# A change to a kernel

A Trainium2 kernel in Tile. Each change is traced through the code before it is run; then its result is given, and at the end why.

## The kernel

This version passes the check below.

~~~python
from contextlib import ExitStack
import concourse.bass as bass
import concourse.tile as tile
from concourse import bass_isa, mybir
from concourse._compat import with_exitstack
F32 = mybir.dt.float32
F16 = mybir.dt.float16
BF = mybir.dt.bfloat16
I32 = mybir.dt.int32
U8 = mybir.dt.uint8
AF = mybir.ActivationFunctionType
ALU = mybir.AluOpType
AX = mybir.AxisListType
PSUM = bass.MemoryType.PSUM
EXPO = 0x7F800000
XS = 64.0
TIE = 1.0 - 2.0 ** -22
RND = 2.0 ** 22
ORDER = (("h", 10), ("l1", 0), ("o", 7), ("v", 6), ("q", 2), ("g0", 8), ("l2", 7), ("d", 10), ("g1", 8), ("g2", 8), ("s", 3), ("x", 4))
BUFX = None
WENG = 0
FILL = 0.3
RAMP = 6.0
W0 = 0.2
D0 = 3.0
DSTEP = 0.3
NQ4 = 1
NPH = 1
PASSES = ((0, 0), (0, 1), (1, 0))
@with_exitstack
def tile_xattn_fp4_ffn(
    ctx: ExitStack,
    tc: tile.TileContext,
    x: bass.AP,
    cx: bass.AP,
    mask: bass.AP,
    Wq: bass.AP,
    bq: bass.AP,
    Wk: bass.AP,
    bk: bass.AP,
    Wv: bass.AP,
    bv: bass.AP,
    Wo: bass.AP,
    bo: bass.AP,
    w_gate: bass.AP,
    w_up: bass.AP,
    w_down: bass.AP,
    out: bass.AP,
):
    nc = tc.nc
    NB, S, D = x.shape
    KV = cx.shape[1]
    FF = w_gate.shape[0]
    H, DK, P, Q = 16, 32, 128, 16
    G = D // P
    NX = D // Q
    NH = FF // Q
    FC = FF // P
    ST = S // P
    CH = [(0, 512), (512, 512), (1024, 384)]
    PC = 10
    SCW = H * KV
    const = ctx.enter_context(tc.tile_pool(name="const", bufs=1))
    sm = ctx.enter_context(tc.tile_pool(name="sm", bufs=2))
    wk = ctx.enter_context(tc.tile_pool(name="wk", bufs=2))
    dram = ctx.enter_context(tc.tile_pool(name="dram", bufs=1, space=bass.MemoryType.DRAM))
    ps = ctx.enter_context(tc.tile_pool(name="ps", bufs=2, space=PSUM))
    BUFS = dict(BUFX) if BUFX else dict(
        x=4, xin=2, xhl=2, xT=2, qst=1, sc=1, pT=2, an=1, ahl=1, aT=2, xc=1, xqhl=1, xqT=2, sg=2, hh=2,
        ah=1, nqh=1, hqhl=1, hT=1, ax=1, nqx=1,
    )
    def buf(tag, shape, dt, name=None):
        return wk.tile([P] + list(shape), dt, tag=tag, name=name or tag, bufs=BUFS[tag])
    def small(n, name, dt=F32):
        return sm.tile([P, n], dt, tag=f"{name}_{n}", name=name)
    def pmm(n, name):
        return ps.tile([P, 512], F32, tag="mm", name=name)[:, :n]
    wqT = const.tile([P, 2 * G, D], F16, name="wqT")
    woT = const.tile([P, 2 * G, D], F16, name="woT")
    wgT = const.tile([P, 2 * G, FF], F16, name="wgT")
    wuT = const.tile([P, 2 * G, FF], F16, name="wuT")
    wdT = const.tile([P, 2 * FC, D], F16, name="wdT")
    cxf = cx.rearrange("b k d -> (b k) d")
    NK = NB * KV
    NCT = (NK + P - 1) // P
    def room(t, first, n):
        return t.rearrange("p a d -> p (a d)").bitcast(F32)[:, first * D : (first + n) * D].rearrange("p (i d) -> p i d", d=D)
    raw_k, raw_v, raw_c = room(wdT, 0, G), room(wdT, G, G), room(wdT, 2 * G, NCT)
    raw_q = room(woT, 0, G)
    raw_os = [buf("pT", [2, D], F32, "raw_o") for _ in range(G // 2)]
    flat_u = wuT.rearrange("p a d -> p (a d)")
    wkT = flat_u[:, : 2 * G * D].rearrange("p (a d) -> p a d", d=D)
    wvT = flat_u[:, 2 * G * D : 4 * G * D].rearrange("p (a d) -> p a d", d=D)
    cxT = flat_u[:, 4 * G * D : 4 * G * D + 2 * G * NCT * P].rearrange("p (a d) -> p a d", d=NCT * P)
    bq_sb = const.tile([P, G], F32, name="bq_sb")
    bk_sb = const.tile([P, G], F32, name="bk_sb")
    bo_sb = const.tile([P, D], F32, name="bo_sb")
    bv_sb = buf("an", [D], F32, "bv_sb")
    full = NK // P
    if NK % P:
        nc.gpsimd.memset(raw_c[:, full], 0.0)
        nc.sync.dma_start(raw_c[: NK % P, full], cxf[full * P :])
    for i in range(full):
        nc.sync.dma_start(raw_c[:, i], cxf[i * P : (i + 1) * P])
    nc.sync.dma_start(raw_k, Wk.rearrange("(i p) d -> p i d", p=P))
    nc.sync.dma_start(raw_v, Wv.rearrange("(i p) d -> p i d", p=P))
    nc.sync.dma_start(raw_q, Wq.rearrange("(i p) d -> p i d", p=P))
    nc.sync.dma_start(bq_sb, bq.rearrange("(g p) -> p g", p=P))
    nc.sync.dma_start(bk_sb, bk.rearrange("(g p) -> p g", p=P))
    nc.sync.dma_start(bv_sb, bv.partition_broadcast(P))
    for i in range(G // 2):
        nc.sync.dma_start(raw_os[i], Wo[2 * i * P : 2 * (i + 1) * P].rearrange("(i p) d -> p i d", p=P))
    nc.sync.dma_start(bo_sb, bo.partition_broadcast(P))
    phalf = const.tile([P, 1], F32, name="phalf")
    nhalf = const.tile([P, 1], F32, name="nhalf")
    nc.gpsimd.memset(phalf, 0.5)
    nc.gpsimd.memset(nhalf, -0.5)
    one2 = const.tile([2, P], F16, name="one2")
    nc.gpsimd.memset(one2, 1.0)
    sel = const.tile([P, 3 * P], F16, name="sel")
    nc.gpsimd.memset(sel, 1.0)
    nc.gpsimd.affine_select(
        out=sel, in_=sel, pattern=[[1, 3 * P]], compare_op=ALU.is_equal, fill=0.0, base=-P, channel_multiplier=-1
    )
    mval = const.tile([P, ST, KV], BF, name="mval")
    mu8 = buf("aT", [ST, KV], U8, "mu8")
    nc.sync.dma_start(mu8, mask.rearrange("a b (t p) k -> p (a b t) k", p=P))
    nc.vector.tensor_scalar(mval, mu8, 2.0 ** 101, -(2.0 ** 100), ALU.mult, ALU.add)
    def pow2(a, n, name):
        p = const.tile([P, n], F32, name=name + "_p")
        v = const.tile([P, n], F32, name=name + "_v")
        nc.vector.tensor_scalar(p.bitcast(I32), a.bitcast(I32), EXPO, None, ALU.bitwise_and)
        nc.vector.tensor_scalar(v.bitcast(I32), a.bitcast(I32), EXPO, EXPO, ALU.bitwise_and, ALU.bitwise_xor)
        return p, v
    def allmax(a, n, name):
        r = const.tile([P, n], F32, name=name + "_r")
        nc.gpsimd.partition_all_reduce(r, a, P, bass_isa.ReduceOp.max)
        nc.vector.tensor_scalar(r, r, 1e-30, None, ALU.max)
        return r
    def amax(o, src, axis=AX.X):
        nc.vector.tensor_reduce(out=o, in_=src, op=ALU.max, axis=axis, apply_absolute_value=True)
    def product(o, lhs, rhs, n, last=True):
        k = 0
        for c in range(n):
            for a, b in PASSES:
                nc.tensor.matmul(o, lhs(a, c), rhs(b, c), start=(k == 0), stop=(last and k == 3 * n - 1))
                k += 1
    def split(hl, src):
        nc.scalar.activation(hl[:, 0], src, AF.Copy)
        nc.vector.tensor_tensor(hl[:, 1], src, hl[:, 0], ALU.subtract)
    def flat(hl):
        return hl.rearrange("p a d -> p (a d)")
    def put(dst, raw, i, scale, tag, lo):
        hl = buf(tag, [2, D], F16, "whl")
        src = raw[:, i % raw.shape[1]]
        if lo is nc.vector:
            nc.scalar.activation(hl[:, 0], src, AF.Copy, scale=scale)
            lo.scalar_tensor_tensor(hl[:, 1], src, scale, hl[:, 0], ALU.mult, ALU.subtract)
        else:
            nc.scalar.activation(src, src, AF.Copy, scale=scale)
            nc.scalar.activation(hl[:, 0], src, AF.Copy)
            lo.tensor_tensor(hl[:, 1], src, hl[:, 0], ALU.subtract)
        nc.sync.dma_start_transpose(out=dst[:, :, i * P : (i + 1) * P], in_=flat(hl))
    wsum = const.tile([P, G], F32, name="wsum")
    for i in range(G):
        junk = buf("xc", [D], F32, "junk")
        nc.scalar.activation(junk, raw_q[:, i], AF.Square, accum_out=wsum[:, i : i + 1])
    mx5 = const.tile([P, 5], F32, name="mx5")
    for j, raw in ((3, raw_c), (0, raw_k), (1, raw_v), (2, raw_os[0]), (4, raw_os[1])):
        amax(mx5[:, j : j + 1], raw, AX.XY)
    mx4 = mx5[:, :4]
    nc.vector.tensor_tensor(mx5[:, 2:3], mx5[:, 2:3], mx5[:, 4:5], ALU.max)
    r4 = allmax(mx4, 4, "m4")
    p4, v4 = pow2(r4, 4, "m4")
    sc4 = const.tile([P, 4], F32, name="sc4")
    nc.vector.tensor_scalar(sc4, v4, 2.0 ** 13, None, ALU.mult)
    un4 = const.tile([P, 4], F32, name="un4")
    nc.vector.tensor_scalar(un4, p4, 2.0 ** -14, None, ALU.mult)
    un2 = const.tile([P, 2], F32, name="un2")
    nc.vector.tensor_scalar(un2, un4[:, 0:2], un4[:, 3:4], None, ALU.mult)
    tags = ("xqhl", "ahl", "xhl", "xT")
    work = [(cxT, raw_c, i, sc4[:, 3:4]) for i in range(NCT)]
    work += [(wkT, raw_k, i, sc4[:, 0:1]) for i in range(G)]
    work += [(wvT, raw_v, i, sc4[:, 1:2]) for i in range(G)]
    for k, w in enumerate(work):
        put(*w, tags[k % 4], nc.vector if k % 2 else nc.gpsimd)
    sq = const.tile([P, G], F32, name="sq")
    nc.vector.tensor_scalar(sq, wsum, 1e-36, None, ALU.max)
    nc.gpsimd.tensor_tensor(sq, sq, phalf.to_broadcast([P, G]), ALU.pow)
    ab = const.tile([P, G], F32, name="ab")
    nc.scalar.activation(ab, bq_sb, AF.Abs)
    nc.vector.scalar_tensor_tensor(sq, sq, 22.7, ab, ALU.mult, ALU.add)
    pq, vq = pow2(sq, G, "sq")
    sgw = const.tile([P, G], F32, name="sgw")
    nc.vector.tensor_scalar(sgw, vq, 2.0 ** 13 / XS, None, ALU.mult)
    bqs = const.tile([P, G], F32, name="bqs")
    nc.vector.scalar_tensor_tensor(bqs, vq, 2.0 ** 13, bq_sb, ALU.mult, ALU.mult)
    usg = const.tile([P, G], F32, name="usg")
    nc.vector.tensor_scalar(usg, pq, 2.0 ** -14, None, ALU.mult)
    for i in range(G):
        put(wqT, raw_q, i, sgw[:, i : i + 1], tags[i], nc.vector if i % 2 else nc.gpsimd)
    qd = dram.tile([G, P], F32, name="qd")
    nc.sync.dma_start(qd.rearrange("g p -> p g"), bqs)
    brow = buf("xin", [D], F32, "brow")
    nc.sync.dma_start(brow[0:1], qd.rearrange("(o g) p -> o (g p)", o=1))
    bqh = const.tile([2, D], F16, name="bqh")
    bql = buf("nqx", [D], F16, "bql")
    nc.scalar.activation(bqh[0:1], brow[0:1], AF.Copy)
    nc.vector.tensor_tensor(bql[0:1], brow[0:1], bqh[0:1], ALU.subtract)
    nc.sync.dma_start(bqh[1:2], bql[0:1])
    kf = buf("sc", [G, NK], F32, "kf")
    kmx = const.tile([P, 2], F32, name="kmx")
    for g in range(G):
        o = pmm(NK, "kps")
        product(o, lambda a, c: wkT[:, a * G + c, g * P : (g + 1) * P], lambda b, c: cxT[:, b * G + c, :NK], G)
        nc.scalar.activation(kf[:, g], o, AF.Identity, scale=un2[:, 0:1], bias=bk_sb[:, g : g + 1])
        nc.vector.tensor_scalar(kf[:, g], kf[:, g], usg[:, g : g + 1], None, ALU.mult)
    amax(kmx[:, 0:1], kf, AX.XY)
    vf = []
    vparts = const.tile([P, NB], F32, name="vparts")
    nc.gpsimd.memset(vparts, 0.0)
    for b in range(NB):
        o = pmm(D, "vps")
        product(o[:KV], lambda a, c: cxT[:, a * G + c, b * KV : (b + 1) * KV], lambda b_, c: wvT[:, b_ * G + c, :], G)
        t = buf("x", [D], F32, "vf")
        nc.vector.scalar_tensor_tensor(t[:KV], o[:KV], un2[:KV, 1:2], bv_sb[:KV], ALU.mult, ALU.add)
        amax(vparts[:KV, b : b + 1], t[:KV])
        vf.append(t)
    nc.vector.tensor_reduce(out=kmx[:, 1:2], in_=vparts, op=ALU.max, axis=AX.X)
    rk = allmax(kmx, 2, "kv")
    pk, vk = pow2(rk, 2, "kv")
    sck = const.tile([P, 2], F32, name="sck")
    nc.vector.tensor_scalar(sck, vk, 2.0 ** 13, None, ALU.mult)
    esc = const.tile([P, 1], F32, name="esc")
    nc.vector.tensor_scalar(esc, pk[:, 0:1], 2.0 ** -14 / DK ** 0.5, None, ALU.mult)
    cov = const.tile([P, 1], F32, name="cov")
    nc.vector.tensor_scalar(cov, pk[:, 1:2], 2.0 ** -14, None, ALU.mult)
    nc.vector.tensor_scalar(cov, cov, un4[:, 2:3], None, ALU.mult)
    khl = flat_u[:, : 2 * G * NK].rearrange("p (a g k) -> p a g k", a=2, g=G)
    kd = dram.tile([2, DK, 4, G, NK], F16, name="kd")
    for g in range(G):
        nc.scalar.activation(khl[:, 0, g], kf[:, g], AF.Copy, scale=sck[:, 0:1])
        nc.vector.scalar_tensor_tensor(khl[:, 1, g], kf[:, g], sck[:, 0:1], khl[:, 0, g], ALU.mult, ALU.subtract)
    for a in range(2):
        for i in range(4):
            nc.sync.dma_start(kd[a, :, i], khl[32 * i : 32 * i + 32, a])
    vd = dram.tile([NB, KV, 2, H, 33], F16, name="vd")
    for b in range(NB):
        o = 2 * G * D + b * 2 * H * 33
        vhl = flat_u[:, o : o + 2 * H * 33].rearrange("p (a h d) -> p a h d", a=2, h=H)
        nc.gpsimd.memset(vhl[:, 0], 1.0)
        nc.gpsimd.memset(vhl[:, 1], 0.0)
        v3 = vf[b].rearrange("p (h d) -> p h d", h=H)
        nc.scalar.activation(vhl[:KV, 0, :, :DK], v3[:KV], AF.Copy, scale=sck[:KV, 1:2])
        nc.vector.scalar_tensor_tensor(
            vhl[:KV, 1, :, :DK], v3[:KV], sck[:KV, 1:2], vhl[:KV, 0, :, :DK], ALU.mult, ALU.subtract
        )
        nc.sync.dma_start(vd[b], vhl[:KV])
    for i in range(G):
        put(woT, raw_os[i // 2], i, sc4[:, 2:3], tags[i], nc.vector if i % 2 else nc.gpsimd)
    CH0 = [(c * P) // KV for c in range(PC)]
    CH1 = [min(H - 1, (c * P + P - 1) // KV) for c in range(PC)]
    def batch(b):
        kst = wk.tile([96, H, KV], F16, tag="kst", name="kst", bufs=2)
        for s, a in enumerate((0, 0, 1)):
            nc.sync.dma_start(
                kst[32 * s : 32 * s + 32], kd[a, :, :, :, b * KV : (b + 1) * KV].rearrange("d i g k -> d (i g) k")
            )
        vt = buf("ah" if b else "sc", [2, H, 33], F16, "vt")
        nc.sync.dma_start(vt[:KV], vd[b])
        vb = wk.tile([P, 2, PC, 99], F16, tag="vblk", name="vblk", bufs=2)
        for c in range(PC):
            n = CH1[c] - CH0[c] + 1
            o = ps.tile([P, 512], F32, tag="sa", name="selps")[:, :198].rearrange("p (a e) -> p a e", a=2)
            for h in range(CH0[c], CH1[c] + 1):
                r = h * KV - c * P
                e = (h - CH0[c]) * 33
                for a in range(2):
                    nc.tensor.matmul(
                        o[:, a, e : e + 33],
                        sel[:KV, P - r : 2 * P - r],
                        vt[:KV, a, h],
                        start=True,
                        stop=True,
                        skip_group_check=True,
                    )
            nc.scalar.activation(vb[:, :, c, : n * 33], o[:, :, : n * 33], AF.Copy)
        return kst, vb
    def fp4(hl, src, rinv, nsh, nsl, nb, bg, a, nq, eng):
        blocks = "p (b j) -> p b j"
        s3 = src.rearrange(blocks, j=Q)
        nc.gpsimd.tensor_tensor(s3, s3, rinv.unsqueeze(2).to_broadcast([P, nb, Q]), ALU.mult)
        nc.scalar.activation(a, src, AF.Abs, scale=RND)
        nc.vector.scalar_tensor_tensor(src, a, 1.5 * RND, src, ALU.max, ALU.add)
        nq = nq.rearrange("p (j b) -> p j b", b=nb)
        nc.vector.scalar_tensor_tensor(
            nq.rearrange("p j b -> p b j"), a.rearrange(blocks, j=Q), 1.5 * RND, s3, ALU.max, ALU.subtract
        )
        for k, s in enumerate((nsh, nsl)):
            e = eng if k else nc.vector
            if bg == nb:
                o = hl[:, k].rearrange("p (j b) -> p j b", b=nb)
                e.tensor_tensor(o, nq, s.unsqueeze(1).to_broadcast([P, Q, nb]), ALU.mult)
            else:
                o = hl[:, k].rearrange("p (i j b) -> p i j b", j=Q, b=bg)
                s4 = s.rearrange("p (i b) -> p i b", b=bg).unsqueeze(2).to_broadcast([P, nb // bg, Q, bg])
                e.tensor_tensor(o, nq.rearrange("p j (i b) -> p i j b", b=bg), s4, ALU.mult)
    BX = P // Q
    nsc3 = const.tile([P, 3], F32, name="nsc3")
    cg = const.tile([P, 3], F32, name="cg")
    wam = [buf("sg", [G, NH], F32, "wam") for _ in range(2)] + [const.tile([P, G, NH], F32, name="wamd")]
    def weight_source(j, i):
        if j == 2:
            return w_down[i * P : (i + 1) * P]
        return (w_gate, w_up)[j].rearrange("(i p) d -> p i d", p=P)[:, :, i * P : (i + 1) * P]
    def weight_load(t, j, i):
        nc.sync.dma_start(t if j == 2 else t.rearrange("p (i d) -> p i d", d=P), weight_source(j, i))
        return t
    def block_max(t, j, i):
        amax(wam[j][:, i], t.rearrange("p (b j) -> p b j", j=Q))
    def weight_scale(j):
        m = const.tile([P, 1], F32, name=f"wm{j}")
        amax(m, wam[j], AX.XY)
        p, v = pow2(allmax(m, 1, f"wm{j}"), 1, f"wm{j}")
        nc.vector.tensor_scalar(nsc3[:, j : j + 1], v, -(2.0 ** 13), None, ALU.mult)
        nc.vector.tensor_scalar(cg[:, j : j + 1], p, 2.0 ** -14 / (XS if j < 2 else 1.0), None, ALU.mult)
    def block_scales(am, nsc):
        s = small(NH, "sh")
        nc.gpsimd.tensor_scalar(s, am, 1.0 / 6.0, 1e-12, ALU.mult, ALU.max)
        ri = small(NH, "rih")
        nc.vector.reciprocal(ri, s)
        nc.gpsimd.tensor_scalar(ri, ri, TIE, None, ALU.mult)
        nsc = nsc(s) if callable(nsc) else nsc
        sh = small(NH, "shh", BF)
        nc.gpsimd.tensor_scalar(sh, s, nsc, None, ALU.mult)
        sl = small(NH, "slh", F16)
        nc.vector.scalar_tensor_tensor(sl, s, nsc, sh, ALU.mult, ALU.subtract)
        return ri, sh, sl
    def weight_put(t, j, i):
        ri, sh, sl = block_scales(wam[j][:, i], nsc3[:, j : j + 1])
        hl = t.bitcast(F16).rearrange("p (a d) -> p a d", a=2)
        a, nq = buf("ah", [FF], BF, "wa"), buf("nqh", [FF], BF, "wnq")
        fp4(hl, t, ri, sh, sl, NH, NH if j == 2 else BX, a, nq, nc.gpsimd if i < WENG else nc.vector)
        if j == 2:
            nc.sync.dma_start_transpose(out=wdT[:, :, i * P : (i + 1) * P], in_=flat(hl))
        else:
            for k in range(2):
                o = (wgT, wuT)[j][:, k * G + i].rearrange("p (i r) -> p i r", r=P)
                nc.sync.dma_start_transpose(out=o, in_=hl[:, k])
    up_rooms = wdT.rearrange("p a d -> p (a d)").bitcast(F32)
    parts = {}
    def expand():
        for i in range(G):
            parts[0, i] = weight_load(buf(("hh", "hh", "hT", "hqhl")[i], [FF], F32, "wraw"), 0, i)
        for i in range(G):
            block_max(parts[0, i], 0, i)
        weight_scale(0)
        for i in range(G):
            weight_put(parts[0, i], 0, i)
        for i in range(G):
            parts[1, i] = weight_load(up_rooms[:, i * FF : (i + 1) * FF], 1, i)
        for i in range(G):
            block_max(parts[1, i], 1, i)
        weight_scale(1)
        for i in range(G):
            weight_put(parts[1, i], 1, i)
    def down_room(i, name):
        return weight_load(buf(("hT", "hqhl")[i % 2], [FF], F32, name), 2, i)
    tasks = [(W0, expand)]
    tasks += [(D0 + i * DSTEP, lambda i=i: block_max(down_room(i, "wmraw"), 2, i)) for i in range(G)]
    tasks += [(D0 + G * DSTEP, lambda: weight_scale(2))]
    tasks += [(D0 + (G + i) * DSTEP, lambda i=i: weight_put(down_room(i, "wraw"), 2, i)) for i in range(G)]
    q4s = [const.tile([P, H, 4, DK], F16, name=f"q4_{i}") for i in range(NQ4)]
    for q4 in q4s:
        nc.gpsimd.memset(q4[:, :, 3], 0.0)
    phs = [const.tile([P, 2, PC * P], F16, name=f"ph_{i}") for i in range(NPH)]
    for ph in phs:
        nc.gpsimd.memset(ph[:, :, SCW:], 0.0)
    tiles = {}
    keys = {}
    def rstd(t, k, f):
        st = small(6, "st" + k)
        nc.vector.bn_stats(st, t)
        mv = small(2, "mv" + k)
        nc.vector.bn_aggr(mv, st)
        ve = small(1, "ve" + k)
        nc.gpsimd.tensor_scalar(ve, mv[:, 1:2], 1e-5, None, ALU.add)
        r0 = small(1, "r0" + k)
        nc.gpsimd.tensor_tensor(r0, ve, nhalf, ALU.pow)
        e = small(1, "e" + k)
        nc.vector.tensor_scalar(e, ve, r0, r0, ALU.mult, ALU.mult)
        nc.vector.tensor_scalar(e, e, -0.5, 1.5, ALU.mult, ALU.add)
        rs = small(1, "rs" + k)
        nc.vector.tensor_scalar(rs, e, r0, f, ALU.mult, ALU.mult)
        return mv, rs
    def transposed(tag, hl, n):
        t = buf(tag, [n, P], F16)
        nc.sync.dma_start_transpose(out=t, in_=hl)
        return t
    def ln1(t):
        b, r = divmod(t, ST)
        T = tiles[t] = {}
        if r == 0:
            keys[b] = batch(b)
        xt = buf("xin", [D], F32)
        nc.sync.dma_start(xt, x[b, r * P : (r + 1) * P])
        mv, rs = rstd(xt, "1", XS)
        nb_ = small(1, "nb")
        nc.vector.tensor_scalar(nb_, mv[:, 0:1], rs, -1.0, ALU.mult, ALU.mult)
        nc.scalar.activation(xt, xt, AF.Identity, scale=rs, bias=nb_)
        hl = buf("xhl", [2, D], F16)
        split(hl, xt)
        T["xT"] = transposed("xT", flat(hl), 2 * G)
    def residual(t):
        b, r = divmod(t, ST)
        xt = tiles[t]["x"] = buf("x", [D], F32)
        nc.sync.dma_start(xt, x[b, r * P : (r + 1) * P])
        nc.gpsimd.tensor_tensor(xt, xt, bo_sb, ALU.add)
    def query(t):
        T = tiles[t]
        xT = T.pop("xT")
        o = pmm(D, "qps")
        product(o, lambda a, c: xT[:, a * G + c, :], lambda b_, c: wqT[:, b_ * G + c, :], G, last=False)
        nc.tensor.matmul(o, one2, bqh, start=False, stop=True)
        q3 = o.rearrange("p (h d) -> p h d", d=DK)
        q4 = q4s[t % NQ4]
        nc.scalar.activation(q4[:, :, 0:3:2], q3.unsqueeze(2).to_broadcast([P, H, 2, DK]), AF.Copy)
        nc.vector.tensor_tensor(q4[:, :, 1], q3, q4[:, :, 0], ALU.subtract)
        T["qT"] = transposed("qst", q4.rearrange("p h s d -> p (h s d)"), H)
    def scores(t):
        T = tiles[t]
        b, r = divmod(t, ST)
        qT = T.pop("qT")
        kst = keys[b][0]
        sc = buf("sc", [SCW], F32)
        for h0 in range(0, H, 6):
            n = min(6, H - h0)
            o = ps.tile([P, 512], F32, tag="sa", name="scps")[:, : n * KV]
            for i in range(n):
                g, j = divmod(h0 + i, 4)
                nc.tensor.matmul(
                    o[:, i * KV : (i + 1) * KV],
                    qT[:96, h0 + i, :],
                    kst[:, 4 * j + g, :],
                    start=True,
                    stop=True,
                    skip_group_check=True,
                )
            nc.vector.tensor_tensor(
                sc[:, h0 * KV : (h0 + n) * KV].rearrange("p (h k) -> p h k", k=KV),
                o.rearrange("p (h k) -> p h k", k=KV),
                mval[:, r, :].unsqueeze(1).to_broadcast([P, n, KV]),
                ALU.min,
            )
        s3 = sc.rearrange("p (h k) -> p h k", k=KV)
        mx = small(H, "mx")
        nc.vector.tensor_reduce(out=mx, in_=s3, op=ALU.max, axis=AX.X)
        nm = small(H, "nmx")
        nc.vector.tensor_scalar(nm, mx, esc, -1.0, ALU.mult, ALU.mult)
        for h in range(H):
            nc.scalar.activation(s3[:, h], s3[:, h], AF.Exp, scale=esc, bias=nm[:, h : h + 1])
        ph = phs[t % NPH]
        split(ph[:, :, :SCW], sc)
        T["pT"] = transposed("pT", flat(ph), 2 * PC)
    def values(t):
        T = tiles[t]
        vb = keys[t // ST][1]
        pT = T.pop("pT")
        an = buf("an", [D], F32)
        an3 = an.rearrange("p (h d) -> p h d", d=DK)
        for half in range(2):
            o = ps.tile([P, 512], F32, tag="sa", name="avps")[:, : 8 * 33]
            todo = []
            for c in range(PC):
                lo, hi = max(CH0[c], 8 * half), min(CH1[c], 8 * half + 7)
                if lo <= hi:
                    todo += [(c, lo, hi, a, b_) for a, b_ in PASSES]
            for k, (c, lo, hi, a, b_) in enumerate(todo):
                rows = min(P, SCW - c * P)
                nc.tensor.matmul(
                    o[:, (lo - 8 * half) * 33 : (hi + 1 - 8 * half) * 33],
                    pT[:rows, a * PC + c, :],
                    vb[:rows, b_, c, (lo - CH0[c]) * 33 : (hi + 1 - CH0[c]) * 33],
                    start=(k == 0),
                    stop=(k == len(todo) - 1),
                    skip_group_check=True,
                )
            o3 = o.rearrange("p (h e) -> p h e", e=33)
            rc = small(8, "rc")
            nc.vector.reciprocal(rc, o3[:, :, 32])
            nc.vector.tensor_tensor(
                an3[:, 8 * half : 8 * half + 8, :], o3[:, :, :DK], rc.unsqueeze(2).to_broadcast([P, 8, DK]), ALU.mult
            )
        hl = buf("ahl", [2, D], F16)
        split(hl, an)
        T["aT"] = transposed("aT", flat(hl), 2 * G)
    def outproj(t):
        T = tiles[t]
        aT = T.pop("aT")
        o = pmm(D, "ops")
        product(o, lambda a, c: aT[:, a * G + c, :], lambda b_, c: woT[:, b_ * G + c, :], G)
        nc.vector.scalar_tensor_tensor(T["x"], o, cov, T["x"], ALU.mult, ALU.add)
    def ln2(t):
        T = tiles[t]
        mv, r6 = rstd(T["x"], "2", 1.0 / 6.0)
        nm = small(1, "nm")
        nc.vector.tensor_scalar(nm, mv[:, 0:1], -1.0, None, ALU.mult)
        xc = buf("xc", [D], F32)
        nc.scalar.activation(xc, T["x"], AF.Identity, bias=nm)
        am = small(NX, "amx")
        amax(am, xc.rearrange("p (b j) -> p b j", j=Q))
        s = small(NX, "sx")
        nc.gpsimd.tensor_scalar(s, am, r6, 1e-12, ALU.mult, ALU.max)
        ri = small(NX, "rix")
        nc.vector.reciprocal(ri, s)
        nc.vector.tensor_scalar(ri, ri, r6, 6.0 * TIE, ALU.mult, ALU.mult)
        sh = small(NX, "shx", BF)
        nc.gpsimd.tensor_scalar(sh, s, -XS, None, ALU.mult)
        sl = small(NX, "slx", F16)
        nc.vector.scalar_tensor_tensor(sl, s, -XS, sh, ALU.mult, ALU.subtract)
        hl = buf("xqhl", [2, D], F16)
        fp4(hl, xc, ri, sh, sl, NX, BX, buf("ax", [D], BF), buf("nqx", [D], BF), nc.vector)
        T["xqT"] = transposed("xqT", flat(hl), 2 * G)
    def gateup(k):
        def run(t):
            T = tiles[t]
            c0, n = CH[k]
            if k == 0:
                T["h"] = buf("hh", [FF], F32)
            xqT = T["xqT"]
            og = ps.tile([P, 512], F32, tag="gu", name="gps", bufs=4)[:, :n]
            product(og, lambda a, c: xqT[:, a * G + c, :], lambda b_, c: wgT[:, b_ * G + c, c0 : c0 + n], G)
            ou = ps.tile([P, 512], F32, tag="gu", name="ups", bufs=4)[:, :n]
            product(ou, lambda a, c: xqT[:, a * G + c, :], lambda b_, c: wuT[:, b_ * G + c, c0 : c0 + n], G)
            sg = buf("sg", [512], F32)[:, :n]
            nc.scalar.activation(sg, og, AF.Silu, scale=cg[:, 0:1])
            nc.vector.scalar_tensor_tensor(T["h"][:, c0 : c0 + n], ou, cg[:, 1:2], sg, ALU.mult, ALU.mult)
        return run
    def hquant(t):
        T = tiles[t]
        hh = T.pop("h")
        am = small(NH, "amh")
        amax(am, hh.rearrange("p (b j) -> p b j", j=Q))
        def scale(s):
            smx = small(1, "smx")
            nc.vector.tensor_reduce(out=smx, in_=s, op=ALU.max, axis=AX.X)
            pw = small(1, "pw")
            iv = small(1, "iv")
            nc.vector.tensor_scalar(pw.bitcast(I32), smx.bitcast(I32), EXPO, None, ALU.bitwise_and)
            nc.vector.tensor_scalar(iv.bitcast(I32), smx.bitcast(I32), EXPO, EXPO, ALU.bitwise_and, ALU.bitwise_xor)
            nt_ = small(1, "nt")
            nc.vector.tensor_scalar(nt_, iv, -(2.0 ** 11), None, ALU.mult)
            cd = T["cd"] = small(1, "cd")
            nc.gpsimd.tensor_scalar(cd, pw, cg[:, 2:3], 2.0 ** -12, ALU.mult, ALU.mult)
            return nt_
        ri, sh, sl = block_scales(am, scale)
        hl = buf("hqhl", [2, FF], F16)
        fp4(hl, hh, ri, sh, sl, NH, NH, buf("ah", [FF], BF), buf("nqh", [FF], BF), nc.vector)
        T["hT"] = transposed("hT", flat(hl), 2 * FC)
    def down(t):
        T = tiles.pop(t)
        b, r = divmod(t, ST)
        hT = T["hT"]
        o = pmm(D, "dps")
        product(o, lambda a, c: hT[:, a * FC + c, :], lambda b_, c: wdT[:, b_ * FC + c, :], FC)
        nc.vector.scalar_tensor_tensor(T["x"], o, T["cd"], T["x"], ALU.mult, ALU.add)
        nc.sync.dma_start(out[b, r * P : (r + 1) * P], T["x"])
    N = NB * ST
    STAGES = dict(
        q=query, g0=gateup(0), g1=gateup(1), g2=gateup(2), o=outproj, l2=ln2, s=scores, h=hquant, d=down, v=values,
        l1=ln1, x=residual,
    )
    jobs = []
    for t in range(N):
        pace = min(1.0, FILL + (1.0 - FILL) * t / RAMP)
        jobs += [(t + pace * (o + k / len(ORDER)), STAGES[n], (t,)) for k, (n, o) in enumerate(ORDER)]
    jobs.sort(key=lambda job: job[0])
    first = next(k for k, job in enumerate(jobs) if job[1] is hquant)
    jobs = sorted(jobs[:first] + [(k, f, ()) for k, f in tasks], key=lambda job: job[0]) + jobs[first:]
    for _, f, args in jobs:
        f(*args)
_INS = [
    "x",
    "ctx_1024",
    "mask_1x1xSxS2_bk0",
    "L0_xattn_Wq",
    "L0_xattn_bq",
    "L0_xattn_Wk",
    "L0_xattn_bk",
    "L0_xattn_Wv",
    "L0_xattn_bv",
    "L0_xattn_Wo",
    "L0_xattn_bo",
    "L0_ffn_w_gate",
    "L0_ffn_w_up",
    "L0_ffn_w_down",
]
def kernel(**inputs):
    import numpy as _np
    import concourse.bacc as _bacc
    import concourse.tile as _tile
    from concourse import mybir as _mybir
    from concourse.bass_utils import run_bass_kernel_spmd as _run
    nc = _bacc.Bacc("TRN2", target_bir_lowering=False, num_devices=1)
    arrays, args = {}, []
    for name in _INS:
        a = _np.ascontiguousarray(inputs[name])
        arrays[f"in_{name}_dram"] = a
        args.append(nc.dram_tensor(f"in_{name}_dram", a.shape, _mybir.dt.from_np(a.dtype), kind="ExternalInput").ap())
    shape = _np.shape(inputs["x"])
    args.append(nc.dram_tensor("out_0_dram", shape, _mybir.dt.float32, kind="ExternalOutput").ap())
    with _tile.TileContext(nc) as tc:
        tile_xattn_fp4_ffn(tc, *args)
    r = _run(nc, [arrays], core_ids=[0])
    return r.results[0]["out_0_dram"]
~~~

## The check

Each version is built for the chip and then run in the instruction-level simulator with its race detector on. The run must end, and the outputs must be finite and agree with the reference within bounds. A version can fail by a data race, a semaphore race, a deadlock, NaN or inf, wrong values, a read of memory that it has not written, or a refusal by the build. The simulator fills memory that was never written with NaN and refuses most reads of bytes that still belong to an earlier tile. Tile gives a tile its slot at its first write; tiles of one tag take their slots in the order in which the code first writes them, while other ready work may be reordered; a deadlock over slots is found when the kernel is built.

## Change 1, to the kernel above

~~~diff
--- before.py
+++ after.py
@@ -1,7 +1,7 @@
 from contextlib import ExitStack
 import concourse.bass as bass
 import concourse.tile as tile
-from concourse import bass_isa, mybir
+from concourse import mybir
 from concourse._compat import with_exitstack
 F32 = mybir.dt.float32
 F16 = mybir.dt.float16
@@ -19,11 +19,7 @@
 ORDER = (("h", 10), ("l1", 0), ("o", 7), ("v", 6), ("q", 2), ("g0", 8), ("l2", 7), ("d", 10), ("g1", 8), ("g2", 8), ("s", 3), ("x", 4))
 BUFX = None
 WENG = 0
-FILL = 0.3
-RAMP = 6.0
-W0 = 0.2
-D0 = 3.0
-DSTEP = 0.3
+INTRO = "l1:0 q:0 s:0 ga x:0 v:0 o:0 l2:0 gp:0 gp:1 gp:2 gp:3 ua up:0 up:1 up:2 up:3 l1:1 q:1 s:1 x:1 v:1 o:1 l2:1 l1:2 g0:0 g1:0 g2:0 q:2 s:2 da:0 da:1 da:2 da:3 ds dp:0 dp:1 dp:2 dp:3 x:2 v:2 h:0 o:2 l2:2 g0:1 g1:1 g2:1 l1:3 q:3 s:3 d:0 h:1"
 NQ4 = 1
 NPH = 1
 PASSES = ((0, 0), (0, 1), (1, 0))
@@ -103,10 +99,10 @@
     for i in range(full):
         nc.sync.dma_start(raw_c[:, i], cxf[i * P : (i + 1) * P])
     nc.sync.dma_start(raw_k, Wk.rearrange("(i p) d -> p i d", p=P))
-    nc.sync.dma_start(raw_v, Wv.rearrange("(i p) d -> p i d", p=P))
     nc.sync.dma_start(raw_q, Wq.rearrange("(i p) d -> p i d", p=P))
     nc.sync.dma_start(bq_sb, bq.rearrange("(g p) -> p g", p=P))
     nc.sync.dma_start(bk_sb, bk.rearrange("(g p) -> p g", p=P))
+    nc.sync.dma_start(raw_v, Wv.rearrange("(i p) d -> p i d", p=P))
     nc.sync.dma_start(bv_sb, bv.partition_broadcast(P))
     for i in range(G // 2):
         nc.sync.dma_start(raw_os[i], Wo[2 * i * P : 2 * (i + 1) * P].rearrange("(i p) d -> p i d", p=P))
@@ -122,6 +118,13 @@
     nc.gpsimd.affine_select(
         out=sel, in_=sel, pattern=[[1, 3 * P]], compare_op=ALU.is_equal, fill=0.0, base=-P, channel_multiplier=-1
     )
+    ident = const.tile([P, P], F32, name="ident")
+    nc.gpsimd.memset(ident, 1.0)
+    nc.gpsimd.affine_select(
+        out=ident, in_=ident, pattern=[[1, P]], compare_op=ALU.is_equal, fill=0.0, base=0, channel_multiplier=-1
+    )
+    ones = const.tile([8, P], F32, name="ones")
+    nc.gpsimd.memset(ones, 1.0)
     mval = const.tile([P, ST, KV], BF, name="mval")
     mu8 = buf("aT", [ST, KV], U8, "mu8")
     nc.sync.dma_start(mu8, mask.rearrange("a b (t p) k -> p (a b t) k", p=P))
@@ -134,8 +137,14 @@
         return p, v
     def allmax(a, n, name):
         r = const.tile([P, n], F32, name=name + "_r")
-        nc.gpsimd.partition_all_reduce(r, a, P, bass_isa.ReduceOp.max)
-        nc.vector.tensor_scalar(r, r, 1e-30, None, ALU.max)
+        t = ps.tile([P, 512], F32, tag="gu", name="maxps", bufs=4)
+        nc.tensor.transpose(t[:n, :P], a, ident)
+        nc.vector.tensor_reduce(out=r[:n, 0:1], in_=t[:n, :P], op=ALU.max, axis=AX.X)
+        d = const.tile([n, n], F32, name=name + "_d")
+        nc.vector.tensor_scalar(d, ident[:n, :n], r[:n, 0:1], None, ALU.mult)
+        o = ps.tile([P, 512], F32, tag="gu", name="allps", bufs=4)
+        nc.tensor.matmul(o[:, :n], ones[:n], d, start=True, stop=True)
+        nc.vector.tensor_scalar(r, o[:, :n], 1e-30, None, ALU.max)
         return r
     def amax(o, src, axis=AX.X):
         nc.vector.tensor_reduce(out=o, in_=src, op=ALU.max, axis=axis, apply_absolute_value=True)
@@ -150,40 +159,37 @@
         nc.vector.tensor_tensor(hl[:, 1], src, hl[:, 0], ALU.subtract)
     def flat(hl):
         return hl.rearrange("p a d -> p (a d)")
-    def put(dst, raw, i, scale, tag, lo):
-        hl = buf(tag, [2, D], F16, "whl")
-        src = raw[:, i % raw.shape[1]]
-        if lo is nc.vector:
-            nc.scalar.activation(hl[:, 0], src, AF.Copy, scale=scale)
-            lo.scalar_tensor_tensor(hl[:, 1], src, scale, hl[:, 0], ALU.mult, ALU.subtract)
-        else:
-            nc.scalar.activation(src, src, AF.Copy, scale=scale)
-            nc.scalar.activation(hl[:, 0], src, AF.Copy)
-            lo.tensor_tensor(hl[:, 1], src, hl[:, 0], ALU.subtract)
-        nc.sync.dma_start_transpose(out=dst[:, :, i * P : (i + 1) * P], in_=flat(hl))
+    tags = ("xqhl", "ahl", "xhl", "xT")
+    nput = [0]
+    def put(dst, raw, scale):
+        for i in range(dst.shape[2] // P):
+            hl = buf(tags[nput[0] % 4], [2, D], F16, "whl")
+            nput[0] += 1
+            src = raw[i // raw[0].shape[1]][:, i % raw[0].shape[1]]
+            s = scale if scale.shape[1] == 1 else scale[:, i : i + 1]
+            nc.scalar.activation(hl[:, 0], src, AF.Copy, scale=s)
+            nc.vector.scalar_tensor_tensor(hl[:, 1], src, s, hl[:, 0], ALU.mult, ALU.subtract)
+            nc.sync.dma_start_transpose(out=dst[:, :, i * P : (i + 1) * P], in_=flat(hl))
+    def scales(raws, name):
+        n = len(raws)
+        m = const.tile([P, n], F32, name=name + "_m")
+        for j, raw in enumerate(raws):
+            amax(m[:, j : j + 1], raw[0], AX.XY)
+            for t in raw[1:]:
+                e = const.tile([P, 1], F32, name=name + "_e")
+                amax(e, t, AX.XY)
+                nc.vector.tensor_tensor(m[:, j : j + 1], m[:, j : j + 1], e, ALU.max)
+        p, v = pow2(allmax(m, n, name), n, name)
+        nc.vector.tensor_scalar(v, v, 2.0 ** 13, None, ALU.mult)
+        nc.vector.tensor_scalar(p, p, 2.0 ** -14, None, ALU.mult)
+        return [v[:, j : j + 1] for j in range(n)], [p[:, j : j + 1] for j in range(n)]
     wsum = const.tile([P, G], F32, name="wsum")
     for i in range(G):
         junk = buf("xc", [D], F32, "junk")
         nc.scalar.activation(junk, raw_q[:, i], AF.Square, accum_out=wsum[:, i : i + 1])
-    mx5 = const.tile([P, 5], F32, name="mx5")
-    for j, raw in ((3, raw_c), (0, raw_k), (1, raw_v), (2, raw_os[0]), (4, raw_os[1])):
-        amax(mx5[:, j : j + 1], raw, AX.XY)
-    mx4 = mx5[:, :4]
-    nc.vector.tensor_tensor(mx5[:, 2:3], mx5[:, 2:3], mx5[:, 4:5], ALU.max)
-    r4 = allmax(mx4, 4, "m4")
-    p4, v4 = pow2(r4, 4, "m4")
-    sc4 = const.tile([P, 4], F32, name="sc4")
-    nc.vector.tensor_scalar(sc4, v4, 2.0 ** 13, None, ALU.mult)
-    un4 = const.tile([P, 4], F32, name="un4")
-    nc.vector.tensor_scalar(un4, p4, 2.0 ** -14, None, ALU.mult)
-    un2 = const.tile([P, 2], F32, name="un2")
-    nc.vector.tensor_scalar(un2, un4[:, 0:2], un4[:, 3:4], None, ALU.mult)
-    tags = ("xqhl", "ahl", "xhl", "xT")
-    work = [(cxT, raw_c, i, sc4[:, 3:4]) for i in range(NCT)]
-    work += [(wkT, raw_k, i, sc4[:, 0:1]) for i in range(G)]
-    work += [(wvT, raw_v, i, sc4[:, 1:2]) for i in range(G)]
-    for k, w in enumerate(work):
-        put(*w, tags[k % 4], nc.vector if k % 2 else nc.gpsimd)
+    (sc_c, sc_k), (un_c, un_k) = scales([[raw_c], [raw_k]], "ck")
+    put(cxT, [raw_c], sc_c)
+    put(wkT, [raw_k], sc_k)
     sq = const.tile([P, G], F32, name="sq")
     nc.vector.tensor_scalar(sq, wsum, 1e-36, None, ALU.max)
     nc.gpsimd.tensor_tensor(sq, sq, phalf.to_broadcast([P, G]), ALU.pow)
@@ -197,8 +203,6 @@
     nc.vector.scalar_tensor_tensor(bqs, vq, 2.0 ** 13, bq_sb, ALU.mult, ALU.mult)
     usg = const.tile([P, G], F32, name="usg")
     nc.vector.tensor_scalar(usg, pq, 2.0 ** -14, None, ALU.mult)
-    for i in range(G):
-        put(wqT, raw_q, i, sgw[:, i : i + 1], tags[i], nc.vector if i % 2 else nc.gpsimd)
     qd = dram.tile([G, P], F32, name="qd")
     nc.sync.dma_start(qd.rearrange("g p -> p g"), bqs)
     brow = buf("xin", [D], F32, "brow")
@@ -208,66 +212,88 @@
     nc.scalar.activation(bqh[0:1], brow[0:1], AF.Copy)
     nc.vector.tensor_tensor(bql[0:1], brow[0:1], bqh[0:1], ALU.subtract)
     nc.sync.dma_start(bqh[1:2], bql[0:1])
+    (sc_v, sc_o), (un_v, un_o) = scales([[raw_v], raw_os], "vo")
+    put(wvT, [raw_v], sc_v)
+    put(wqT, [raw_q], sgw)
     kf = buf("sc", [G, NK], F32, "kf")
-    kmx = const.tile([P, 2], F32, name="kmx")
+    kmx = const.tile([P, 1], F32, name="kmx")
+    un = const.tile([P, 2], F32, name="un")
+    nc.vector.tensor_scalar(un[:, 0:1], un_k, un_c, None, ALU.mult)
     for g in range(G):
         o = pmm(NK, "kps")
         product(o, lambda a, c: wkT[:, a * G + c, g * P : (g + 1) * P], lambda b, c: cxT[:, b * G + c, :NK], G)
-        nc.scalar.activation(kf[:, g], o, AF.Identity, scale=un2[:, 0:1], bias=bk_sb[:, g : g + 1])
+        nc.scalar.activation(kf[:, g], o, AF.Identity, scale=un[:, 0:1], bias=bk_sb[:, g : g + 1])
         nc.vector.tensor_scalar(kf[:, g], kf[:, g], usg[:, g : g + 1], None, ALU.mult)
-    amax(kmx[:, 0:1], kf, AX.XY)
+    amax(kmx, kf, AX.XY)
+    pk, vk = pow2(allmax(kmx, 1, "k"), 1, "k")
+    nc.vector.tensor_scalar(vk, vk, 2.0 ** 13, None, ALU.mult)
+    esc = const.tile([P, 1], F32, name="esc")
+    nc.vector.tensor_scalar(esc, pk, 2.0 ** -14 / DK ** 0.5, None, ALU.mult)
+    khl = flat_u[:, : 2 * G * NK].rearrange("p (a g k) -> p a g k", a=2, g=G)
+    for g in range(G):
+        nc.scalar.activation(khl[:, 0, g], kf[:, g], AF.Copy, scale=vk)
+        nc.vector.scalar_tensor_tensor(khl[:, 1, g], kf[:, g], vk, khl[:, 0, g], ALU.mult, ALU.subtract)
     vf = []
+    nc.vector.tensor_scalar(un[:, 1:2], un_v, un_c, None, ALU.mult)
+    vmx = const.tile([P, 1], F32, name="vmx")
     vparts = const.tile([P, NB], F32, name="vparts")
     nc.gpsimd.memset(vparts, 0.0)
     for b in range(NB):
         o = pmm(D, "vps")
         product(o[:KV], lambda a, c: cxT[:, a * G + c, b * KV : (b + 1) * KV], lambda b_, c: wvT[:, b_ * G + c, :], G)
         t = buf("x", [D], F32, "vf")
-        nc.vector.scalar_tensor_tensor(t[:KV], o[:KV], un2[:KV, 1:2], bv_sb[:KV], ALU.mult, ALU.add)
+        nc.vector.scalar_tensor_tensor(t[:KV], o[:KV], un[:KV, 1:2], bv_sb[:KV], ALU.mult, ALU.add)
         amax(vparts[:KV, b : b + 1], t[:KV])
         vf.append(t)
-    nc.vector.tensor_reduce(out=kmx[:, 1:2], in_=vparts, op=ALU.max, axis=AX.X)
-    rk = allmax(kmx, 2, "kv")
-    pk, vk = pow2(rk, 2, "kv")
-    sck = const.tile([P, 2], F32, name="sck")
-    nc.vector.tensor_scalar(sck, vk, 2.0 ** 13, None, ALU.mult)
-    esc = const.tile([P, 1], F32, name="esc")
-    nc.vector.tensor_scalar(esc, pk[:, 0:1], 2.0 ** -14 / DK ** 0.5, None, ALU.mult)
+    nc.vector.tensor_reduce(out=vmx, in_=vparts, op=ALU.max, axis=AX.X)
+    pv, vv = pow2(allmax(vmx, 1, "v"), 1, "v")
+    nc.vector.tensor_scalar(vv, vv, 2.0 ** 13, None, ALU.mult)
     cov = const.tile([P, 1], F32, name="cov")
-    nc.vector.tensor_scalar(cov, pk[:, 1:2], 2.0 ** -14, None, ALU.mult)
-    nc.vector.tensor_scalar(cov, cov, un4[:, 2:3], None, ALU.mult)
-    khl = flat_u[:, : 2 * G * NK].rearrange("p (a g k) -> p a g k", a=2, g=G)
-    kd = dram.tile([2, DK, 4, G, NK], F16, name="kd")
-    for g in range(G):
-        nc.scalar.activation(khl[:, 0, g], kf[:, g], AF.Copy, scale=sck[:, 0:1])
-        nc.vector.scalar_tensor_tensor(khl[:, 1, g], kf[:, g], sck[:, 0:1], khl[:, 0, g], ALU.mult, ALU.subtract)
-    for a in range(2):
-        for i in range(4):
-            nc.sync.dma_start(kd[a, :, i], khl[32 * i : 32 * i + 32, a])
-    vd = dram.tile([NB, KV, 2, H, 33], F16, name="vd")
+    nc.vector.tensor_scalar(cov, pv, un_o, 2.0 ** -14, ALU.mult, ALU.mult)
+    vhls = []
     for b in range(NB):
         o = 2 * G * D + b * 2 * H * 33
         vhl = flat_u[:, o : o + 2 * H * 33].rearrange("p (a h d) -> p a h d", a=2, h=H)
         nc.gpsimd.memset(vhl[:, 0], 1.0)
         nc.gpsimd.memset(vhl[:, 1], 0.0)
         v3 = vf[b].rearrange("p (h d) -> p h d", h=H)
-        nc.scalar.activation(vhl[:KV, 0, :, :DK], v3[:KV], AF.Copy, scale=sck[:KV, 1:2])
+        nc.scalar.activation(vhl[:KV, 0, :, :DK], v3[:KV], AF.Copy, scale=vv[:KV])
         nc.vector.scalar_tensor_tensor(
-            vhl[:KV, 1, :, :DK], v3[:KV], sck[:KV, 1:2], vhl[:KV, 0, :, :DK], ALU.mult, ALU.subtract
+            vhl[:KV, 1, :, :DK], v3[:KV], vv[:KV], vhl[:KV, 0, :, :DK], ALU.mult, ALU.subtract
         )
-        nc.sync.dma_start(vd[b], vhl[:KV])
-    for i in range(G):
-        put(woT, raw_os[i // 2], i, sc4[:, 2:3], tags[i], nc.vector if i % 2 else nc.gpsimd)
+        vhls.append(vhl)
+    put(woT, raw_os, sc_o)
+    kd = dram.tile([2, DK, 4, G, NK], F16, name="kd")
+    vd = dram.tile([NB, KV, 2, H, 33], F16, name="vd")
+    if NB > 1:
+        for a in range(2):
+            for i in range(4):
+                nc.sync.dma_start(kd[a, :, i], khl[32 * i : 32 * i + 32, a])
+        for b in range(1, NB):
+            nc.sync.dma_start(vd[b], vhls[b][:KV])
     CH0 = [(c * P) // KV for c in range(PC)]
     CH1 = [min(H - 1, (c * P + P - 1) // KV) for c in range(PC)]
-    def batch(b):
+    def batch_keys(b):
         kst = wk.tile([96, H, KV], F16, tag="kst", name="kst", bufs=2)
-        for s, a in enumerate((0, 0, 1)):
-            nc.sync.dma_start(
-                kst[32 * s : 32 * s + 32], kd[a, :, :, :, b * KV : (b + 1) * KV].rearrange("d i g k -> d (i g) k")
-            )
-        vt = buf("ah" if b else "sc", [2, H, 33], F16, "vt")
-        nc.sync.dma_start(vt[:KV], vd[b])
+        if b:
+            for s, a in enumerate((0, 0, 1)):
+                nc.sync.dma_start(
+                    kst[32 * s : 32 * s + 32], kd[a, :, :, :, b * KV : (b + 1) * KV].rearrange("d i g k -> d (i g) k")
+                )
+            return kst
+        for i in range(4):
+            o = ps.tile([P, 512], F32, tag="sa", name="kstps")[:96, : G * KV].rearrange("p (g k) -> p g k", g=G)
+            for s, a in enumerate((0, 0, 1)):
+                nc.tensor.matmul(
+                    o[32 * s : 32 * s + 32], sel[:, P + 32 * i : P + 32 * i + 32], khl[:, a, :, :KV], start=True, stop=True
+                )
+            nc.scalar.activation(kst[:, G * i : G * i + G], o, AF.Copy)
+        return kst
+    def batch_values(b):
+        vt = vhls[0]
+        if b:
+            vt = buf("ah", [2, H, 33], F16, "vt")
+            nc.sync.dma_start(vt[:KV], vd[b])
         vb = wk.tile([P, 2, PC, 99], F16, tag="vblk", name="vblk", bufs=2)
         for c in range(PC):
             n = CH1[c] - CH0[c] + 1
@@ -285,7 +311,7 @@
                         skip_group_check=True,
                     )
             nc.scalar.activation(vb[:, :, c, : n * 33], o[:, :, : n * 33], AF.Copy)
-        return kst, vb
+        return vb
     def fp4(hl, src, rinv, nsh, nsl, nb, bg, a, nq, eng):
         blocks = "p (b j) -> p b j"
         s3 = src.rearrange(blocks, j=Q)
@@ -349,27 +375,22 @@
                 nc.sync.dma_start_transpose(out=o, in_=hl[:, k])
     up_rooms = wdT.rearrange("p a d -> p (a d)").bitcast(F32)
     parts = {}
-    def expand():
-        for i in range(G):
-            parts[0, i] = weight_load(buf(("hh", "hh", "hT", "hqhl")[i], [FF], F32, "wraw"), 0, i)
-        for i in range(G):
-            block_max(parts[0, i], 0, i)
-        weight_scale(0)
-        for i in range(G):
-            weight_put(parts[0, i], 0, i)
-        for i in range(G):
-            parts[1, i] = weight_load(up_rooms[:, i * FF : (i + 1) * FF], 1, i)
-        for i in range(G):
-            block_max(parts[1, i], 1, i)
-        weight_scale(1)
-        for i in range(G):
-            weight_put(parts[1, i], 1, i)
+    def wide_max(j):
+        def run():
+            for i in range(G):
+                room = up_rooms[:, i * FF : (i + 1) * FF] if j else buf(("hh", "hh", "hT", "hqhl")[i], [FF], F32, "wraw")
+                parts[j, i] = weight_load(room, j, i)
+                block_max(parts[j, i], j, i)
+            weight_scale(j)
+        return run
     def down_room(i, name):
         return weight_load(buf(("hT", "hqhl")[i % 2], [FF], F32, name), 2, i)
-    tasks = [(W0, expand)]
-    tasks += [(D0 + i * DSTEP, lambda i=i: block_max(down_room(i, "wmraw"), 2, i)) for i in range(G)]
-    tasks += [(D0 + G * DSTEP, lambda: weight_scale(2))]
-    tasks += [(D0 + (G + i) * DSTEP, lambda i=i: weight_put(down_room(i, "wraw"), 2, i)) for i in range(G)]
+    tasks = {"ga": wide_max(0), "ua": wide_max(1), "ds": lambda: weight_scale(2)}
+    for i in range(G):
+        tasks[f"gp:{i}"] = lambda i=i: weight_put(parts[0, i], 0, i)
+        tasks[f"up:{i}"] = lambda i=i: weight_put(parts[1, i], 1, i)
+        tasks[f"da:{i}"] = lambda i=i: block_max(down_room(i, "wmraw"), 2, i)
+        tasks[f"dp:{i}"] = lambda i=i: weight_put(down_room(i, "wraw"), 2, i)
     q4s = [const.tile([P, H, 4, DK], F16, name=f"q4_{i}") for i in range(NQ4)]
     for q4 in q4s:
         nc.gpsimd.memset(q4[:, :, 3], 0.0)
@@ -378,6 +399,7 @@
         nc.gpsimd.memset(ph[:, :, SCW:], 0.0)
     tiles = {}
     keys = {}
+    vals = {}
     def rstd(t, k, f):
         st = small(6, "st" + k)
         nc.vector.bn_stats(st, t)
@@ -401,7 +423,7 @@
         b, r = divmod(t, ST)
         T = tiles[t] = {}
         if r == 0:
-            keys[b] = batch(b)
+            keys[b] = batch_keys(b)
         xt = buf("xin", [D], F32)
         nc.sync.dma_start(xt, x[b, r * P : (r + 1) * P])
         mv, rs = rstd(xt, "1", XS)
@@ -431,7 +453,7 @@
         T = tiles[t]
         b, r = divmod(t, ST)
         qT = T.pop("qT")
-        kst = keys[b][0]
+        kst = keys[b]
         sc = buf("sc", [SCW], F32)
         for h0 in range(0, H, 6):
             n = min(6, H - h0)
@@ -462,9 +484,11 @@
         ph = phs[t % NPH]
         split(ph[:, :, :SCW], sc)
         T["pT"] = transposed("pT", flat(ph), 2 * PC)
+        if r == 0:
+            vals[b] = batch_values(b)
     def values(t):
         T = tiles[t]
-        vb = keys[t // ST][1]
+        vb = vals[t // ST]
         pT = T.pop("pT")
         an = buf("an", [D], F32)
         an3 = an.rearrange("p (h d) -> p h d", d=DK)
@@ -570,14 +594,16 @@
         q=query, g0=gateup(0), g1=gateup(1), g2=gateup(2), o=outproj, l2=ln2, s=scores, h=hquant, d=down, v=values,
         l1=ln1, x=residual,
     )
-    jobs = []
-    for t in range(N):
-        pace = min(1.0, FILL + (1.0 - FILL) * t / RAMP)
-        jobs += [(t + pace * (o + k / len(ORDER)), STAGES[n], (t,)) for k, (n, o) in enumerate(ORDER)]
-    jobs.sort(key=lambda job: job[0])
-    first = next(k for k, job in enumerate(jobs) if job[1] is hquant)
-    jobs = sorted(jobs[:first] + [(k, f, ()) for k, f in tasks], key=lambda job: job[0]) + jobs[first:]
-    for _, f, args in jobs:
+    jobs = INTRO.split()
+    for k in range(N + max(o for _, o in ORDER)):
+        jobs += [f"{n}:{k - o}" for n, o in ORDER if 0 <= k - o < N]
+    done = set()
+    for job in jobs:
+        if job in done:
+            continue
+        done.add(job)
+        n, _, t = job.partition(":")
+        f, args = (tasks[job], ()) if job in tasks else (STAGES[n], (int(t),))
         f(*args)
 _INS = [
     "x",
~~~

### Trace

**Step 1. Inventory, in diff order.**
- The `bass_isa` import goes. The pacing constants become the string `INTRO`.
- The `raw_v` load moves behind `raw_q`, `bq_sb` and `bk_sb`.
- New const tiles are `ident` [128,128] F32 and `ones` [8,128] F32.
- `allmax` becomes transpose, reduce, diagonal and matmul, with two PSUM tiles of tag "gu".
- `put` loops internally. Its tags rotate through `nput`, and the low half is always on Vector. `scales` is new, called for "ck" and "vo".
- K is quantised before V is computed. `un`, `vk`, `vv` and `vmx` replace `un2`, `sck` and a kmx column.
- `khl` and `vhls` stay in `flat_u`. The `kd`/`vd` writes depend on NB > 1.
- `batch` splits. Batch 0 keys go through `sel` matmuls in tag "sa"; batch 0 values read `vhls[0]`.
- `expand` splits into named tasks. The job list is `INTRO` plus a loop with a `done` set.

**Step 2. Shapes.** H·DK gives D=512, so G=4. `CH` ends at 1408=FF, so FC=11 and NH=88. PC=10 gives KV between 73 and 80; 77 is used below. With NB=2, NK=154 and NCT=2. S is not printed.

**Step 3. allmax.** Does every partition get the right maximum?
- `nc.tensor.transpose(t[:n, :P], a, ident)` has stationary [128,n] and moving [128,128], with fp32 output in one bank. `ident` is 1 where j = p.
- The reduce writes `r[:n, 0:1]`, and `d` reads exactly those rows. Row k of `d` holds max_k on the diagonal.
- `ones[:n]` by `d` gives o[p,j] = max_j on all 128 partitions; n is at most 2, inside the 8 rows of `ones`.
- The last `tensor_scalar` rewrites all of `r`. Each Vector instruction has at most one PSUM input.
- Only the exponent is used, and `p` and `v` come from the same value, so a last-bit difference costs nothing.

**Step 4. PSUM.** Tags: mm 2, sa 2, gu 4, eight banks in all. `allmax` asks for "gu" with the same `bufs=4`, and both of its tiles are read at once. No bank is added.

**Step 5. put and scales.**
- `cxT.shape[2] // P` is NCT, and so is `raw_c.shape[1]`. `woT` takes i=0..3 to raw_os[0][0], [0][1], [1][0], [1][1].
- `sgw` has width 4 and is sliced per i; the others have width 1.
- `scales([[raw_c],[raw_k]])` unpacks as c, k; the second call as v, o. `vo_e` is created once.
- `v` carries 2^13 and `p` carries 2^-14. So `cov = pv * un_o * 2^-14` equals the old product, and `un_k * un_c` likewise. `esc` uses the unscaled `pk`.
- `un[:, 1:2]` is written before the V products read it.

**Step 6. Aliases in wuT.**
- `khl` covers the first 2·G·NK elements, inside `wkT` (0..4095), after all K products. `wvT` (4096..8191) and `cxT` (8192 on) stay intact for V.
- `vhls[b]` starts at 4096+1056b, and its memsets are traced after all V products.
- `raw_q` lies in `woT`; `put(wqT…)` precedes `put(woT…)`.
- All are views of one tile, so Tile orders them.

**Step 7. Batch 0 keys.** Is the layout `(i g) k`?
- `sel` is 1 at column 128+p. Columns 128+32i onward pick partition 32i+m into row m.
- For i=0, s=0 the output is rows 0..31, high half; s=1 rows 32..63, high; s=2 rows 64..95, low.
- For i=3, partitions 96..127 go to `kst[:, 12:16]`. `scores` reads `4*j+g`, which matches.
- The contraction reads all 128 partitions of `khl`, each written from `kf`, so no NaN meets a zero. The products are fp16 values times 1, exact in fp32 and on return to fp16.
- Could the second `start=True` wipe the first group? The Trainium skill's PSUM page puts the zero region at the bank times the written quadrants. These are three different quadrants, each group is closed by `stop=True`, and nothing accumulates. Row tiles are identical, so the row-tile collision does not apply.
- The row length 4·77=308 fits 512, and the Copy reads only the 96 written rows.

**Step 8. Batch 0 values and DRAM.** `vt[:KV, a, h]` reads rows written by memset and the two halves. `vd[0]` is never written and never read; `range(1, NB)` covers every b that loads. `kd` is written whole before `batch_keys(1)`.

**Step 9. wuT lifetime.** `l1:0` reads `khl` and `s:0` reads `vhls[0]`. `up:0`, the first overwrite, comes later, so there is only a WAR edge. `vals[0]` is set before `v:0`.

**Step 10. INTRO slots.**
- `ga` takes hh, hh, hT, hqhl; `gp:3` finishes them before `g0:0`.
- `wam` holds the two sg slots, the first until `gp:3` and the second until `up:3`, also before `g0:0`.
- `ua` uses `wdT` as rooms: 4·1408·4 = 22528 bytes, exactly its size. `dp:0` writes `wdT` after `up:3`.
- `da`/`dp` alternate hT and hqhl, and each room is consumed in its own task. `ds` precedes `dp:0`.
- `h:0` follows `dp:3`; `d:0` precedes `h:1`, so the single hT slot frees.
- xqT: `g2:0` precedes `l2:2`. pT: each v precedes the second next s. x: tiles 0, 1, 2 fit 4 slots.

**Step 11. Loop after INTRO.**
- At k=4, `l1:4`; at k=6, `l1:6` needs the third xT before `q:4`. `q:4` does not depend on it and may go ahead.
- At k=8, `s:5` waits for pT of tile 3, freed by `v:3` at k=9, before `s:6`.
- `x:5` (k=9) and `x:6` (k=10) wait for `d:1` and `d:2` at k=11 and 12. `d:1` needs hT from `h:1`, already done, so there is no cycle. `o:5` comes at k=12.
- `h:2` at k=12 follows `d:1`. At the last trip, k=N+9, `h:N-1` then `d:N-1` closes every tile.

**Step 12. Space, in bytes.** Small tiles are counted as 32, taking S=1024.
- Five weight tiles: 83968.
- wk tags: 103280, including kst 4928 and vblk 7920.
- Larger const tiles (bo, one2, sel, mval, wamd, q4, ph, bqh): 15952. Thirty kept small ones: 960. `sm`: 5376.
- New: `ident` and `ones` 1024; 24 small tiles 768.
- The sum is 211328 against about 212992. That fits by roughly 1.6 KB, with S assumed; even doubling S adds 1232.

**Step 13. Weighing.** No ordering or value fault follows. The riskiest access is the batch 0 read of `khl` through three quadrant matmuls; it is closed by `sel[:, P + 32 * i : P + 32 * i + 32]` and by `up:0` standing after `s:0` in `INTRO`. The remaining doubt is the narrow space margin and a slot cycle in the new order. The forecast is a pass.

Verdict before the run: it passes the check (chance of passing: 82 in 100).

### Result

The version passed the check.

## Why change 1 passed

A near version produced NaN or inf:

~~~text
NonfiniteError: ahl_3227 has 5 nonfinite elements, 0.00762939453125%
~~~

From that version to this one:

~~~diff
--- before.py
+++ after.py
@@ -20,9 +20,5 @@
 BUFX = None
 WENG = 0
-FILL = 0.3
-RAMP = 6.0
-W0 = 0.2
-D0 = 3.0
-DSTEP = 0.3
+INTRO = "l1:0 q:0 s:0 ga x:0 v:0 o:0 l2:0 gp:0 gp:1 gp:2 gp:3 ua up:0 up:1 up:2 up:3 l1:1 q:1 s:1 x:1 v:1 o:1 l2:1 l1:2 g0:0 g1:0 g2:0 q:2 s:2 da:0 da:1 da:2 da:3 ds dp:0 dp:1 dp:2 dp:3 x:2 v:2 h:0 o:2 l2:2 g0:1 g1:1 g2:1 l1:3 q:3 s:3 d:0 h:1"
 NQ4 = 1
 NPH = 1
@@ -380,25 +376,20 @@
     up_rooms = wdT.rearrange("p a d -> p (a d)").bitcast(F32)
     parts = {}
-    def expand():
-        for i in range(G):
-            parts[0, i] = weight_load(buf(("hh", "hh", "hT", "hqhl")[i], [FF], F32, "wraw"), 0, i)
-        for i in range(G):
-            block_max(parts[0, i], 0, i)
-        weight_scale(0)
-        for i in range(G):
-            weight_put(parts[0, i], 0, i)
-        for i in range(G):
-            parts[1, i] = weight_load(up_rooms[:, i * FF : (i + 1) * FF], 1, i)
-        for i in range(G):
-            block_max(parts[1, i], 1, i)
-        weight_scale(1)
-        for i in range(G):
-            weight_put(parts[1, i], 1, i)
+    def wide_max(j):
+        def run():
+            for i in range(G):
+                room = up_rooms[:, i * FF : (i + 1) * FF] if j else buf(("hh", "hh", "hT", "hqhl")[i], [FF], F32, "wraw")
+                parts[j, i] = weight_load(room, j, i)
+                block_max(parts[j, i], j, i)
+            weight_scale(j)
+        return run
     def down_room(i, name):
         return weight_load(buf(("hT", "hqhl")[i % 2], [FF], F32, name), 2, i)
-    tasks = [(W0, expand)]
-    tasks += [(D0 + i * DSTEP, lambda i=i: block_max(down_room(i, "wmraw"), 2, i)) for i in range(G)]
-    tasks += [(D0 + G * DSTEP, lambda: weight_scale(2))]
-    tasks += [(D0 + (G + i) * DSTEP, lambda i=i: weight_put(down_room(i, "wraw"), 2, i)) for i in range(G)]
+    tasks = {"ga": wide_max(0), "ua": wide_max(1), "ds": lambda: weight_scale(2)}
+    for i in range(G):
+        tasks[f"gp:{i}"] = lambda i=i: weight_put(parts[0, i], 0, i)
+        tasks[f"up:{i}"] = lambda i=i: weight_put(parts[1, i], 1, i)
+        tasks[f"da:{i}"] = lambda i=i: block_max(down_room(i, "wmraw"), 2, i)
+        tasks[f"dp:{i}"] = lambda i=i: weight_put(down_room(i, "wraw"), 2, i)
     q4s = [const.tile([P, H, 4, DK], F16, name=f"q4_{i}") for i in range(NQ4)]
     for q4 in q4s:
@@ -604,12 +595,14 @@
         l1=ln1, x=residual,
     )
-    jobs = []
-    for t in range(N):
-        pace = min(1.0, FILL + (1.0 - FILL) * t / RAMP)
-        jobs += [(t + pace * (o + k / len(ORDER)), STAGES[n], (t,)) for k, (n, o) in enumerate(ORDER)]
-    jobs.sort(key=lambda job: job[0])
-    first = next(k for k, job in enumerate(jobs) if job[1] is hquant)
-    jobs = sorted(jobs[:first] + [(k, f, ()) for k, f in tasks], key=lambda job: job[0]) + jobs[first:]
-    for _, f, args in jobs:
+    jobs = INTRO.split()
+    for k in range(N + max(o for _, o in ORDER)):
+        jobs += [f"{n}:{k - o}" for n, o in ORDER if 0 <= k - o < N]
+    done = set()
+    for job in jobs:
+        if job in done:
+            continue
+        done.add(job)
+        n, _, t = job.partition(":")
+        f, args = (tasks[job], ()) if job in tasks else (STAGES[n], (int(t),))
         f(*args)
 _INS = [
~~~

The fragile access is batch 0's values. `vt = vhls[0]` is a view of `flat_u`, that is `wuT`, elements 4096 to 5151, and `batch_values(0)` reads it only inside `scores(0)`. `weight_put(parts[1, i], 1, i)` transposes the up weights into the same bytes. Both are views of one tile, so Tile keeps them in code order, whichever that is. The deciding rule comes from the code: the last reader must be traced before the overwrite. In this version `INTRO` has `s:0` ahead of `ua` and `up:0`.

In the near version `expand` had key W0 = 0.2, while `s:0` had 0.3·(3 + 10/12) = 1.15. `l1:0`, at 0.025, still read `khl` in time, but the value matmuls read quantised up weights. The column of ones that forms the softmax sum was gone, so `nc.vector.reciprocal(rc, o3[:, :, 32])` could divide by a value near zero. The message fits: `ahl` is the tile that `values` splits `an` into, and 5 of 128·512 = 65536 elements is the printed percentage, the size of one half. Five rather than 32 in a head suggests overflow of F16, which is likely, not shown.

The kernel before the change also had W0 = 0.2. It was protected because `batch(0)` in `l1:0` loaded `vt` from `vd`, before `expand`.

On a chip. No chip run of this version is shown, and a pass in the simulator leaves that open.

The trace in hindsight. The forecast was right. Step 9 decided it: `l1:0` reads `khl`, `s:0` reads `vhls[0]`, and `up:0` comes later. Step 13 ranks the `khl` read as riskiest but names the same closing order; the near version broke on `vhls[0]`, while its `khl` read was still in time. No ordering or value conclusion is false. The items of Step 12 add up to 211328 bytes, but the step leaves out the padding of SBUF tiles to 32 bytes per partition: two `vblk` tiles of 3960 bytes, `mval` with 1232, and the four `shh` and `slh` tiles with 176 each add 96, so the margin is 96 bytes smaller. Its S = 1024 and KV = 77 are assumptions, since the input shapes are not printed. The pass settles both doubts left open, the space margin and a slot cycle in the new order.

To carry over. When a change drops a DRAM copy and reads staging views inside a weight tile directly, find the last traced reader of each view and check that it stands before the job that fills that tile. Moving a read into a later stage and moving the overwrite job have to be checked together.
